# A change to a kernel

A Trainium2 kernel in raw Bass for eight cores. Each change is traced through the code before it is run; then its result is given, and at the end why.

## The inputs

From the reference program:

~~~python
kernel_name = 'mk_perceiver_d1_seqx_r2_bfb7d6'
~~~

The reference program's inputs, by name, type and shape, before any split over the cores:

~~~text
x: float32 [16, 64, 512]
ctx_768: float32 [16, 512, 384]
L0_xattn_Wq: float32 [512, 512]
L0_xattn_bq: float32 [512]
L0_xattn_Wk: float32 [384, 512]
L0_xattn_bk: float32 [512]
L0_xattn_Wv: float32 [384, 512]
L0_xattn_bv: float32 [512]
L0_xattn_Wo: float32 [512, 512]
L0_xattn_bo: float32 [512]
L0_attn_w_qkv: float32 [512, 3072]
L0_attn_w_out: float32 [1024, 512]
L0_attn_b_out: float32 [512]
L0_attn_ln_gamma: float32 [512]
L0_attn_ln_beta: float32 [512]
L0_ffn_W_fc: float32 [2048, 512]
L0_ffn_b_fc: float32 [2048]
L0_ffn_A_fc: float32 [16, 512]
L0_ffn_B_fc: float32 [2048, 16]
L0_ffn_W_proj: float32 [512, 2048]
L0_ffn_b_proj: float32 [512]
L0_ffn_A_proj: float32 [16, 2048]
L0_ffn_B_proj: float32 [512, 16]
~~~

## The kernel

This version passes the check below. Parts that the changes do not touch are left out, as marked.

~~~python
from contextlib import ExitStack
import numpy as np
import concourse.bass as bass
from concourse import mybir
from concourse.alu_op_type import AluOpType as ALU
ACT = mybir.ActivationFunctionType
F32 = mybir.dt.float32
F32R = mybir.dt.float32r
I32 = mybir.dt.int32
X, XY = mybir.AxisListType.X, mybir.AxisListType.XY
CORES = 8
P = 128
DMA = 16
BANK = 512
SBUF_FROM, SBUF_TO = 16512, 229144
B, Q, S, D, C = 2, 64, 512, 512, 384
TOK = B * Q
DC, CC, SC = D // P, C // P, S // P
HEADS, LHEADS, DH = 16, 32, 32
PAIRS = HEADS // 2
INNER = LHEADS * DH
G = INNER // P
F = 2048
FT = F // P
R = 16
LR = 32
SCALE = DH ** -0.5
CLAMP = 10000.0
REST = 1792
RESTS = 14
RING = 6
BY_VECTOR = (0, 6, 10)
VW = DH + 1
BY_SCALAR = 10
NANS = B * PAIRS + RESTS - len(BY_VECTOR)
QMAX = 127.0
MAGIC = 1.5 * 2.0 ** 23
LORA = 2.0
NORM_EPS = (1e-5, 1e-5, 1e-6, 1e-5)
PIECES = (4, 5, 0, 1, 2, 3)
class Arena:
    def __init__(self, nc, at, to):
        self.nc, self.at, self.to = nc, at, to
    def place(self, name, shape, dtype=F32):
        size = 4 * int(np.prod(shape[1:]))
        t = self.nc.alloc_sbuf_tensor_at(name, shape, dtype, offset=self.at)
        self.last = self.at
        self.at += -(-size // 32) * 32
        assert self.at <= self.to, (name, self.at, self.to)
        return t
    def over(self, name, shape, dtype):
        return self.nc.alloc_sbuf_tensor_at(name, shape, dtype, offset=self.last)
def perceiver(nc, a, out):
    with ExitStack() as st:
        def sem(name):
            return st.enter_context(nc.semaphore(name))
        pairs = [st.enter_context(nc.psum_tensor(f"banks{i}", [P, 2, BANK], F32)) for i in range(4)]
        keep = Arena(nc, SBUF_FROM, SBUF_TO)
        place = keep.place
# ... lines 60 to 67 left out
        bq, bk, bv = (col_biases[:, i, :] for i in range(3))
# ... lines 69 to 114 left out
        early = Arena(nc, ffw_at, keep.at)
        wkh, wk_raw = early.place("wkh", [P, CC, D], F32R), early.place("wk_raw", [P, CC, D])
        wkl = early.over("wkl", [P, CC, D], F32R)
        cth, ctl, ctx_raw = [], [], []
        for b in range(B):
            cth.append(early.place(f"cth{b}", [P, CC, S], F32R))
            ctx_raw.append(early.place(f"ctx_raw{b}", [P, CC, S]))
            ctl.append(early.over(f"ctl{b}", [P, CC, S], F32R))
        wvh, wvl = early.place("wvh", [P, CC, D], F32R), early.place("wvl", [P, CC, D], F32R)
        keys = [None, early.place("keys1", [P, PAIRS, S], F32R)]
        uniform_rows = early.place("uniform_rows", [2 * B, D])
        work_at = keep.at
        work_to = SBUF_TO
        cross = Arena(nc, work_at, work_to)
        keys[0] = cross.place("keys0", [P, PAIRS, S], F32R)
        vals = [cross.place(f"vals{b}", [P, SC, HEADS, VW]) for b in range(B)]
        qT = cross.place("qT", [P, DC, TOK])
        at = cross.over("at", [P, DC, B, Q], F32)
        q_high, q_low = (cross.place(n, [P, PAIRS, B, 2 * Q], F32R) for n in ("q_high", "q_low"))
        probs = [cross.place(f"probs{i}", [P, S]) for i in range(2)]
        probsT = [cross.place(f"probsT{i}", [P, S]) for i in range(2)]
        wv_raw = cross.place("wv_raw", [P, CC, D])
        latent = Arena(nc, work_at, work_to)
        wout = latent.place("wout", [P, G, D])
        qkT = latent.place("qkT", [P, 2 * G, TOK])
# ... lines 140 to 145 left out
        U, S_ps, T_ps, O_ps = ([pair[:, i, :] for i in range(2)] for pair in pairs)
# ... lines 147 to 160 left out
        q_ready, bq_scaled, q_biased, q_is_high, q_spread = sem("q_ready"), sem("bq_scaled"), sem("q_biased"), sem("q_is_high"), sem("q_spread")
        unit_ready, k_high, k_low, v_ready = sem("unit_ready"), sem("k_high"), sem("k_low"), sem("v_ready")
        scores_ready, rawmax_ready, max_ready, exp_done, clamped = (sem(n) for n in ("scores_ready", "rawmax_ready", "max_ready", "exp_done", "clamped"))
        turned, pv_ready, sum_inverted, out_taken = (sem(n) for n in ("turned", "pv_ready", "sum_inverted", "out_taken"))
        copied_by_dve, copied_by_act = sem("copied_by_dve"), sem("copied_by_act")
        nan_step, nan_summed = sem("nan_step"), sem("nan_summed")
        uniform_summed, uniform_copied, uniform_turned, uniform_ready, outs_turned, at_biased, at_ready = (sem(n) for n in ("uniform_summed", "uniform_copied", "uniform_turned", "uniform_ready", "outs_turned", "at_biased", "at_ready"))
# ... lines 168 to 176 left out
        u_ready, u_step, u_packed, u_summed = (sem(n) for n in ("u_ready", "u_step", "u_packed", "u_summed"))
        xT_is_high, xT_is_low = sem("xT_is_high"), sem("xT_is_low")
        h_ready, gelu_done, h_turned, h_is_high, h_is_low = (sem(n) for n in ("h_ready", "gelu_done", "h_turned", "h_is_high", "h_is_low"))
        hscale_ready, unscale_ready, unscale_turned = sem("hscale_ready"), sem("unscale_ready"), sem("unscale_turned")
        half_out, z_ready, o_ready = sem("half_out"), sem("z_ready"), sem("o_ready")
        block = st.enter_context(nc.Block())
        UNITS = [(kind, b, u) for b in range(B) for kind in ("keys", "values") for u in range(DC)]
        BESIDE = {0: [6], 1: [7], **{n: [n + 6] for n in range(2, 10)}}
        SEEN_BESIDE_BY_ACT = {1: (2,), 2: (3,), 3: (4,), 4: (5,), 6: (8,), 7: (9,), 8: (12,), 9: (13,)}
        SEEN_BESIDE_BY_DVE = {0: 0, 6: 6, 8: 10}
        WK_PARTS = slice(0, P), slice(P, 2 * P), slice(2 * P, D)
        def own(e):
            return slice(64 * e, 64 * e + 64)
        def unit_bank(w):
            return (U + S_ps)[w] if w < DC else U[w % 2]
        def used_up(w):
            kind, b, u = UNITS[w]
            return (k_low, 2 * (4 * b + u + 1)) if kind == "keys" else (v_ready, 4 * b + u + 1)
        def seen(i):
            pairs_before = sum(i >= v for v in BY_VECTOR)
            if any(i in (v, v + 1) for v in BY_VECTOR):
                return seen_by_dve, pairs_before
            return seen_by_act, i + 1 - 2 * pairs_before
        def turned_copied(n):
            return (copied_by_dve, n + 1) if n < BY_SCALAR else (copied_by_act, n + 1 - BY_SCALAR)
        def output_half(i):
            return slice((1 - i) * D // 2, (2 - i) * D // 2)
        def by_chunk(ap):
            return ap.rearrange("p (c n) -> p c n", c=4)
        def turned_norm(half):
            return norm_banks[half][:, 0:2 * P].rearrange("p (c n) -> p c n", c=2)
        def latent_values(k, b, e):
            to = lvals[b][64 * e:64 * e + 64, 8 * k:8 * k + 8, e, :]
            return to, S_ps[k][64 * b:64 * b + 64, :].rearrange("p (j e d) -> p j e d", j=8, e=2)[:, :, e, :]
        def all_maxima(w):
            return (S_ps[1], S_ps[0])[w][:, 0:P]
        def octet(o):
            return lprobs[:, 4 * (o // 2):4 * (o // 2) + 4, 2 * (o % 2):2 * (o % 2) + 2, :]
        def queries(r):
            return qT[32 * r:32 * r + 32].rearrange("p c (b q) -> p c b q", b=B)
        def placed_queries(t, r, at_rows):
            by_half = t[32 * at_rows:32 * at_rows + 32].rearrange("p (c i) b n -> p c i b n", i=2)
            return by_half[:, :, r // 2, :, (r % 2) * Q:(r % 2 + 1) * Q]
        def high_queries(r, at_rows):
            return placed_queries(q_high, r, at_rows)
        def low_queries(r):
            return placed_queries(q_low, r, r)
        @block.sync
        def _(sp):
            sp.dma_start(wk_raw[:, :, WK_PARTS[0]], a["wk"][:, :, WK_PARTS[0]]).then_inc(wk_loaded[0], DMA)
            for c in range(CC):
                sp.dma_start(ctx_raw[0][:, c, :], a["ctx"][:, 0, c, :]).then_inc(ctx0_loaded[c], DMA)
            for i in (1, 2):
                sp.dma_start(wk_raw[:, :, WK_PARTS[i]], a["wk"][:, :, WK_PARTS[i]]).then_inc(wk_loaded[i], DMA)
            sp.dma_start(resid[:], a["x"]).then_inc(x_loaded, DMA)
            sp.dma_start(col_biases[:], a["col_biases"]).then_inc(cols_loaded, DMA)
            sp.dma_start(wv_raw[:], a["wv"]).then_inc(wv_loaded, DMA)
            sp.dma_start(wq[:], a["wq"]).then_inc(wq_loaded, DMA)
            sp.dma_start(ctx_raw[1][:], a["ctx"][:, 1]).then_inc(ctx1_loaded, DMA)
            for i in range(RESTS):
                if i >= RING:
                    sp.wait_ge(*seen(i - RING))
                sp.dma_start(rest[(i + 2) % RING][:], a["rest"][:, i * REST:(i + 1) * REST]).then_inc(rest_loaded[(i + 2) % RING], DMA)
                if i == 8:
                    sp.dma_start(wo[:], a["wo"]).then_inc(wo_loaded, DMA)
                    sp.dma_start(bo_rows[:], a["bo"].partition_broadcast(P)).then_inc(bo_loaded, DMA)
            for piece, last in zip(PIECES, (9, 9, 11, 12, 13, 13)):
                sp.wait_ge(*seen(last))
                if last > 10:
                    sp.wait_ge(*seen(11))
                sp.dma_start(wqkv[:, piece], a["wqkv"][:, piece]).then_inc(wqkv_loaded[piece], DMA)
            sp.wait_ge(q_ready, 1)
            sp.dma_start(bout_row[:], a["b_out"].unsqueeze(0)).then_inc(rows_loaded, DMA)
            for n, t in (("gamma", gamma_rows), ("beta", beta_rows), ("b_proj", bproj_rows)):
                sp.dma_start(t[:], a[n].partition_broadcast(P)).then_inc(rows_loaded, DMA)
            sp.dma_start(aT_raw[:], a["aT"]).then_inc(lora_loaded, DMA)
            sp.wait_ge(unit_ready, len(UNITS))
            for i in range(4):
                sp.dma_start(wfc_raw[:, i, :], a["wfc"][:, i, :]).then_inc(wfc_loaded[i], DMA)
            sp.wait_ge(scores_ready, B * PAIRS)
            sp.dma_start(wout[:], a["wout"]).then_inc(wout_loaded, DMA)
            sp.wait_ge(piece_ready, 2)
            sp.dma_start(bfc_raw[:], a["b_fc"]).then_inc(bfc_loaded, DMA)
            for i in range(4):
                sp.dma_start(wpj_raw[:, 4 * i:4 * i + 4, 0:D], a["wpj"][:, 4 * i:4 * i + 4, :]).then_inc(wpj_loaded[i], DMA)
            sp.wait_ge(piece_ready, 6)
            sp.dma_start(bpj_raw[:], a["b_pj"]).then_inc(bpj_loaded, DMA)
            for i in range(2):
                sp.wait_ge(o_ready, i + 1)
                cols = output_half(i)
                sp.dma_start(out[:, cols], o_rows[:, cols]).then_inc(stored, DMA)
            sp.wait_ge(stored, 2 * DMA)
        @block.gpsimd
        def _(pool):
            pool.memset(ident[:], 0.0).then_inc(ident_ready, 1)
            pool.wait_ge(ident_ready, 1)
            pool.affine_select(out=ident[:], in_=ident[:], compare_op=ALU.not_equal, fill=1.0, base=0,
                               pattern=[[-1, P]], channel_multiplier=1).then_inc(ident_ready, 1)
            pool.memset(q_high[:].bitcast(F32), 0.0).then_inc(consts_set, 1)
            pool.memset(q_low[:].bitcast(F32), 0.0).then_inc(consts_set, 1)
            pool.memset(power[:], -0.5).then_inc(consts_set, 1)
            pool.memset(lowest[:], -CLAMP).then_inc(consts_set, 1)
            for b in range(B):
                pool.memset(vals[b][:, :, :, DH:VW], 1.0).then_inc(consts_set, 1)
            pool.wait_ge(consts_set, 6)
            def invert_deviation(k):
                pool.wait_ge(eps_added, k + 1)
                pool.tensor_tensor(rstd[:], variance[:], power[:], ALU.pow).then_inc(rstd_ready, 1)
            invert_deviation(0)
            pool.wait_ge(bo_loaded, DMA)
            pool.wait_ge(xn_ready, 2)
            pool.tensor_tensor(resid[:], resid[:], bo_rows[:], ALU.add).then_inc(x_biased, 1)
            invert_deviation(1)
            pool.wait_ge(xn_ready, 4)
            pool.wait_ge(pv_ready, B * PAIRS)
            for b in range(B):
                pool.memset(lvals[b][:], 0.0).then_inc(lvals_zeroed, 1)
            pool.wait_ge(rows_loaded, 4 * DMA)
            pool.tensor_tensor(resid[:], resid[:], beta_rows[:], ALU.add).then_inc(beta_added, 1)
            def lnormalise(o):
                pool.wait_ge(lsum_inverted, o + 1)
                pool.tensor_tensor(octet(o), octet(o), rowsum[o % 2][:].unsqueeze(3).to_broadcast((P, 4, 2, Q)), ALU.mult).then_inc(lnormed, 1)
            def fc_whole(i):
                pool.wait_ge(fc_rounded, i + 1)
                pool.tensor_scalar(wfc[:, i, :], wfc_raw[:, i, :], -MAGIC, 1.0, ALU.add, ALU.mult).then_inc(fc_ready, 1)
            lnormalise(0)
            lnormalise(1)
            fc_whole(0)
            lnormalise(2)
            lnormalise(3)
            fc_whole(1)
            fc_whole(2)
            invert_deviation(2)
            invert_deviation(3)
            pool.wait_ge(xn_ready, 6)
            pool.tensor_tensor(resid[:], resid[:], bproj_rows[:], ALU.add).then_inc(beta_added, 1)
            pool.wait_ge(beta_added, 2)
            pool.wait_ge(bpj_high, 1)
            rows = slice(2 * LR, 3 * LR)
            pool.tensor_tensor(b_pj[rows], bpj_raw[rows], b_pj[rows].bitcast(F32), ALU.subtract).then_inc(bpj_low, 1)
        @block.scalar
        def _(act):
            def see_rest(i):
                k = seen(i)[1]
                act.wait_ge(rest_loaded[(i + 2) % RING], (i // RING + 1) * DMA)
                act.activation(rest[(i + 2) % RING][:], rest[(i + 2) % RING][:], ACT.Copy, scale=0.0,
                               accum_out=nansum[:, B * PAIRS + k - 1:B * PAIRS + k]).then_inc(seen_by_act, 1)
            def unit(w):
                kind, b, u = UNITS[w]
                act.wait_ge(unit_ready, w + 1)
                if kind == "keys":
                    for e in range(2):
                        act.activation(keys[b][own(e), 2 * u + e, :], unit_bank(w)[own(e), :], ACT.Identity, bias=bk[own(e), u:u + 1]).then_inc(k_high, 1)
                else:
                    act.copy(vals[b][:, u, :, 0:DH], unit_bank(w)[:].rearrange("p (h d) -> p h d", h=HEADS)).then_inc(v_ready, 1)
            def take_norm(k):
                for half in range(2):
                    act.wait_ge(xn_turned, 2 * k + half + 1)
                    act.copy(xnT[:, 2 * half:2 * half + 2, :], turned_norm(half)).then_inc(xnT_ready, 1)
            def exponentials(n):
                act.wait_ge(max_ready, n + 1)
                if n >= 2:
                    act.wait_ge(turned, n - 1)
                act.activation(bounds[n % 2][:], lowest[:], ACT.Exp, bias=negmax[n % 2][:])
                act.activation(probs[n % 2][:], S_ps[n % 2][:], ACT.Exp, bias=negmax[n % 2][:],
                               accum_out=nansum[:, n:n + 1]).then_inc(exp_done, 1)
            def high_keys_weights(part):
                act.wait_ge(wk_loaded[part], DMA)
                act.copy(wkh[:, :, WK_PARTS[part]], wk_raw[:, :, WK_PARTS[part]]).then_inc(wk_high, 1)
            high_keys_weights(0)
            for c in range(CC):
# ... lines 348 to 356 left out
            act.wait_ge(wv_loaded, DMA)
            act.copy(wvh[:], wv_raw[:]).then_inc(wv_high, 1)
            act.wait_ge(q_ready, 1)
            act.wait_ge(bq_scaled, 1)
            for m in range(DC):
                act.activation(qT[:, m, :], T_ps[0][:, m * P:(m + 1) * P], ACT.Identity, bias=bqs[:, m:m + 1], scale=SCALE).then_inc(q_biased, 1)
            act.wait_ge(q_biased, DC)
            act.wait_ge(consts_set, 6)
            for r in range(4):
                act.copy(high_queries(r, r), queries(r)).then_inc(q_is_high, 1)
                if r == 1:
                    unit(3)
            unit(4)
            act.wait_ge(ctx1_loaded, DMA)
            for c in range(CC):
                act.activation(cth[1][:, c, :], ctx_raw[1][:, c, :], ACT.Copy, accum_out=ctxsum[:, c, 1:2]).then_inc(ctx_high, 1)
            def copy_turned(n):
                act.wait_ge(turned, n + 1)
                act.wait_ge(pv_ready, n - 1)
                act.copy(probsT[n % 2][:], T_ps[n % 2][:]).then_inc(copied_by_act, 1)
            unit(5)
            for n in range(B * PAIRS):
                exponentials(n)
                if n > BY_SCALAR:
                    copy_turned(n - 1)
                for w in BESIDE.get(n, ()):
                    unit(w)
                for i in SEEN_BESIDE_BY_ACT.get(n, ()):
                    see_rest(i)
            copy_turned(B * PAIRS - 1)
            act.wait_ge(rows_loaded, 4 * DMA)
            act.wait_ge(y_ready, 2)
            act.copy(ones_row[:], ones[0:1, :]).then_inc(bout_split, 1)
            act.copy(bout_high[:], bout_row[:]).then_inc(bout_split, 1)
            take_norm(1)
            def piece(k):
                act.wait_ge(piece_ready, k + 1)
                i = (0, 2, 1, 3)[k]
                act.copy(qkT[:, 4 * i:4 * i + 4, :], by_chunk((S_ps + T_ps)[k][:])).then_inc(piece_copied, 1)
            def values(k):
                act.wait_ge(piece_ready, 5 + k)
                act.wait_ge(lvals_zeroed, B)
                for b, e in ((0, 0), (0, 1), (1, 0), (1, 1)):
                    to, bank = latent_values(k, b, e)
                    act.copy(to, bank).then_inc(lvals_ready, 1)
            def lexp(o):
                act.wait_ge(shifted, o + 1)
                heads = octet(o).rearrange("p g r k -> p g (r k)")
                act.activation(heads, heads, ACT.Exp, scale=SCALE).then_inc(lexp_done, 1)
            def copy_lturned(o):
                act.wait_ge(lturned, o + 1)
                act.copy(lprobsT[:, 4 * o:4 * o + 4, :], by_chunk(T_ps[o % 2][:])).then_inc(lturned_copied, 1)
            def take_louts(half):
                act.wait_ge(lpv_ready, half + 1)
                act.copy(louts[:, 4 * half:4 * half + 4, :], by_chunk(S_ps[half][:])).then_inc(louts_ready, 1)
            def fc_round(i):
                act.activation(wfc_raw[:, i, :], wfc_raw[:, i, :], ACT.Copy, scale=winv[:, 0:1], bias=MAGIC).then_inc(fc_rounded, 1)
            def pj_round(i):
                act.activation(wpj_raw[:, 4 * i:4 * i + 4, 0:D], wpj_raw[:, 4 * i:4 * i + 4, 0:D], ACT.Copy, scale=winv[:, 1:2], bias=MAGIC).then_inc(pj_round_by_act, 1)
            piece(0)
            piece(1)
# ... lines 418 to 437 left out
            act.copy(aT[:, :, 0:R], aT_raw[:, 0:DC]).then_inc(a_high, 1)
            act.copy(wpj[:, :, D:D + R], aT_raw[:, DC:]).then_inc(a_high, 1)
            act.wait_ge(bfc_loaded, DMA)
            for half in range(2):
                act.copy(b_fc[:, half * F // 2:(half + 1) * F // 2], bfc_raw[:, half * F // 2:(half + 1) * F // 2]).then_inc(bfc_high, 1)
            act.wait_ge(bpj_loaded, DMA)
            act.copy(b_pj[:], bpj_raw[:]).then_inc(bpj_high, 1)
            for half in range(2):
                act.wait_ge(xn_turned, 4 + half + 1)
                act.copy(xT_high[:, 2 * half:2 * half + 2, :], turned_norm(half)).then_inc(xT_is_high, 1)
            act.wait_ge(scale_step, 6)
            pj_round(0)
            pj_round(2)
            act.activation(no_use[:], ident[:, 0:1], ACT.Gelu)
            def gelu(k):
                act.wait_ge(h_ready, k + 1)
                act.activation(h_rows[:, k * BANK:(k + 1) * BANK], (U + S_ps)[k][:], ACT.Gelu, scale=hscale[:]).then_inc(gelu_done, 1)
            def high(k):
                act.wait_ge(h_turned, k + 1)
                act.copy(h_high[:, 4 * k:4 * k + 4, :], by_chunk((T_ps + U)[k][:])).then_inc(h_is_high, 1)
            act.wait_ge(hscale_ready, 1)
            gelu(0)
# ... lines 460 to 467 left out
        def _(dve):
            def half_statistics(src, half):
                dve.bn_stats(stats[:, half, :], src).then_inc(half_seen, 1)
            def moments_of_halves(k):
                dve.wait_ge(half_seen, 2 * k + 2)
                dve.bn_aggr(moments[:], stats[:]).then_inc(moments_ready, 1)
                dve.wait_ge(moments_ready, k + 1)
                dve.tensor_scalar(variance[:], moments[:, 1:2], NORM_EPS[k], None, ALU.add).then_inc(eps_added, 1)
            def statistics(k):
                for half in range(2):
# ... lines 478 to 480 left out
            def normalise():
                for half in range(2):
                    cols = slice(half * D // 2, (half + 1) * D // 2)
                    dve.tensor_scalar(xn[:, cols], resid[:, cols], moments[:, 0:1], rstd[:], ALU.subtract, ALU.mult).then_inc(xn_ready, 1)
            def low(dst, raw, high, done):
                dve.tensor_tensor(dst, raw, high.bitcast(F32), ALU.subtract).then_inc(done, 1)
            def unit(w):
                kind, b, u = UNITS[w]
                if kind == "keys":
                    dve.wait_ge(k_high, 2 * (4 * b + u + 1))
                    for e in range(2):
                        dve.scalar_tensor_tensor(keys[b][own(1 - e), 2 * u + e, :], unit_bank(w)[own(e), :], bk[own(e), u:u + 1],
                                                 keys[b][own(e), 2 * u + e, :].bitcast(F32), ALU.add, ALU.subtract).then_inc(k_low, 1)
            def see_rest(i):
                first, second = rest[(i + 2) % RING], rest[(i + 3) % RING]
                k = seen(i)[1]
                for n in (i, i + 1):
                    dve.wait_ge(rest_loaded[(n + 2) % RING], (n // RING + 1) * DMA)
                at_k = NANS - len(BY_VECTOR) + k - 1
                dve.scalar_tensor_tensor(first[:], first[:], 0.0, second[:], ALU.mult, ALU.mult, accum_out=nansum[:, at_k:at_k + 1]).then_inc(seen_by_dve, 1)
            dve.memset(ones[:], 1.0).then_inc(ones_set, 1)
            def low_keys_weights(part):
                dve.wait_ge(wk_high, part + 1)
                low(wkl[:, :, WK_PARTS[part]], wk_raw[:, :, WK_PARTS[part]], wkh[:, :, WK_PARTS[part]], wk_low)
# ... lines 505 to 513 left out
            dve.wait_ge(cols_loaded, DMA)
            dve.tensor_scalar(bqs[:], bq, SCALE, None, ALU.mult).then_inc(bq_scaled, 1)
            unit(0)
            unit(1)
            unit(2)
            dve.wait_ge(wv_high, 1)
            low(wvl[:], wv_raw[:], wvh[:], wv_low)
            for r in range(4):
                dve.wait_ge(q_is_high, r + 1)
                dve.tensor_tensor(low_queries(r), queries(r), high_queries(r, r).bitcast(F32), ALU.subtract).then_inc(q_spread, 1)
                dve.tensor_copy(high_queries(r, r ^ 2), high_queries(r, r).bitcast(F32)).then_inc(q_spread, 1)
                if r == 1:
                    unit(3)
            def maximum(n):
                dve.wait_ge(scores_ready, n + 1)
                dve.tensor_reduce(rawmax[n % 2][:], S_ps[n % 2][:], X, ALU.max, negate=True).then_inc(rawmax_ready, 1)
                dve.wait_ge(rawmax_ready, n + 1)
                if n >= 2:
                    dve.wait_ge(exp_done, n - 1)
                dve.tensor_scalar(negmax[n % 2][:], rawmax[n % 2][:], CLAMP, -CLAMP, ALU.min, ALU.max).then_inc(max_ready, 1)
            def clamp(n):
                dve.wait_ge(exp_done, n + 1)
                dve.tensor_scalar(probs[n % 2][:], probs[n % 2][:], 1.0, bounds[n % 2][:], ALU.min, ALU.max).then_inc(clamped, 1)
            def copy_turned(n):
                dve.wait_ge(turned, n + 1)
                if n >= 2:
                    dve.wait_ge(pv_ready, n - 1)
                dve.tensor_copy(probsT[n % 2][:], T_ps[n % 2][:]).then_inc(copied_by_dve, 1)
            def take_outputs(g):
                b, half = g // 2, g % 2
                dve.wait_ge(pv_ready, 4 * g + 4)
                o = O_ps[g % 2][:, 0:4 * VW].rearrange("p (j d) -> p j d", j=4)
                dve.reciprocal(rsum[:], o[:, :, DH]).then_inc(sum_inverted, 1)
                dve.wait_ge(sum_inverted, g + 1)
                dst = outs[:, b, half * P:(half + 1) * P].rearrange("p (h e) -> p h e", h=4)
                dve.tensor_tensor(dst, o[:, :, 0:DH], rsum[:].unsqueeze(2).to_broadcast((P, 4, DH)), ALU.mult).then_inc(out_taken, 1)
            def bias_outputs(g):
                b, half = g // 2, g % 2
                chunks = slice(2 * half, 2 * half + 2)
                dve.wait_ge(outs_turned, g + 1)
                dve.tensor_tensor(at[:, chunks, b, :], U[b][:, half * P:(half + 1) * P].rearrange("p (k q) -> p k q", k=2),
                                  bv[:, chunks].unsqueeze(2).to_broadcast((P, 2, Q)), ALU.add).then_inc(at_biased, 1)
            def choose(chunks, batches):
                shape = (P, chunks.stop - chunks.start, batches.stop - batches.start, Q)
                dve.copy_predicated(at[:, chunks, batches], T_ps[0][:, 0:1].bitcast(I32).unsqueeze(1).unsqueeze(2).to_broadcast(shape),
                                    uniform[:, chunks, batches].unsqueeze(3).to_broadcast(shape)).then_inc(at_ready, 1)
            N = B * PAIRS
            maximum(0)
            for n in range(N):
                if n + 1 < N:
                    maximum(n + 1)
                if 0 < n <= BY_SCALAR:
                    copy_turned(n - 1)
                clamp(n)
                for w in BESIDE.get(n, ()):
                    unit(w)
                if n == 0:
                    dve.wait_ge(ctx_high, 2 * CC)
                    low(ctl[1][:], ctx_raw[1][:], cth[1][:], ctx_low)
                    dve.tensor_scalar(ctxmean[:], ctxsum[:], 1.0 / S, None, ALU.mult).then_inc(mean_ready, 1)
                    dve.wait_ge(mean_ready, 1)
                    dve.tensor_copy(mean_parts[:, :, 0, :], ctxmean[:]).then_inc(mean_ready, 1)
                    dve.wait_ge(mean_ready, 2)
                    low(mean_parts[:, :, 1, :], ctxmean[:], mean_parts[:, :, 0, :], mean_ready)
                    dve.wait_ge(ident_ready, 2)
                    dve.tensor_tensor(both_parts[:], ident[0:2 * B, 0:B], ident[0:2 * B, B:2 * B], ALU.add).then_inc(mean_ready, 1)
                if n in SEEN_BESIDE_BY_DVE:
                    see_rest(SEEN_BESIDE_BY_DVE[n])
                if n % 4 == 2 and n > 4:
                    take_outputs(n // 4 - 1)
                if n == 12:
                    dve.wait_ge(uniform_summed, 1)
                    dve.tensor_copy(uniform_rows[:], U[0][0:2 * B, :]).then_inc(uniform_copied, 1)
                if n == 14:
                    bias_outputs(0)
                    bias_outputs(1)
                    dve.wait_ge(uniform_turned, 1)
                    dve.tensor_tensor(uniform[:], U[0][:, DC * Q:DC * Q + DC * B].rearrange("p (k b) -> p k b", k=DC), bv.unsqueeze(2).to_broadcast((P, DC, B)), ALU.add).then_inc(uniform_ready, 1)
            dve.wait_ge(exp_done, N)
            dve.wait_ge(seen_by_act, RESTS - 2 * len(BY_VECTOR))
            dve.wait_ge(seen_by_dve, len(BY_VECTOR))
            dve.tensor_tensor(isnan[:], nansum[:], nansum[:], ALU.not_equal).then_inc(nan_step, 1)
            dve.wait_ge(nan_step, 1)
            dve.tensor_reduce(anynan[:], isnan[:], X, ALU.max).then_inc(nan_step, 1)
            bias_outputs(2)
            dve.wait_ge(nan_summed, 1)
# ... lines 600 to 608 left out
            for half in range(2):
                cols = slice(half * D // 2, (half + 1) * D // 2)
                dve.wait_ge(y_ready, half + 1)
                dve.tensor_tensor(resid[:, cols], y_banks[half][:, 0:D // 2], resid[:, cols], ALU.add).then_inc(x_ready, 1)
                dve.wait_ge(x_ready, half + 1)
                half_statistics(resid[:, cols], half)
# ... lines 615 to 619 left out
            def lmaximum(o):
                dve.wait_ge(lscores_ready, o + 1)
                s = lscore_banks[o % 2].rearrange("p r (g k) -> p r g k", g=G)[:, :, 4 * (o // 2):4 * (o // 2) + 4, :]
                dve.tensor_reduce(rowmax[o % 2][:], s, X, ALU.max).then_inc(lmax_ready, 1)
                dve.wait_ge(lmax_ready, o + 1)
                dve.tensor_tensor(octet(o).rearrange("p g r k -> p r g k"), s, rowmax[o % 2][:].unsqueeze(3).to_broadcast((P, 2, 4, Q)), ALU.subtract).then_inc(shifted, 1)
            def lsum(o):
                dve.wait_ge(lexp_done, o + 1)
                if o >= 2:
                    dve.wait_ge(lnormed, o - 1)
                dve.tensor_reduce(rowsum[o % 2][:], octet(o), X, ALU.add).then_inc(lsum_ready, 1)
                dve.wait_ge(lsum_ready, o + 1)
                dve.reciprocal(rowsum[o % 2][:], rowsum[o % 2][:]).then_inc(lsum_inverted, 1)
            def part_max(w, i, raw, loaded, axes=X):
                dve.wait_ge(loaded, DMA)
                dve.tensor_reduce(absmax[:, w, i:i + 1], raw, axes, ALU.max, apply_absolute_value=True).then_inc(part_seen, 1)
            def fc_part(i):
                part_max(0, i, wfc_raw[:, i, :], wfc_loaded[i])
            def fc_last_whole():
                dve.wait_ge(fc_rounded, 4)
                dve.tensor_scalar(wfc[:, 3, :], wfc_raw[:, 3, :], MAGIC, None, ALU.subtract).then_inc(fc_last_ready, 1)
            def pj_round(i):
                dve.tensor_scalar(wpj_raw[:, 4 * i:4 * i + 4, 0:D], wpj_raw[:, 4 * i:4 * i + 4, 0:D], winv[:, 1:2], MAGIC, ALU.mult, ALU.add).then_inc(pj_round_by_dve, 1)
            def pj_whole(i):
                dve.wait_ge((pj_round_by_act, pj_round_by_dve)[i % 2], i // 2 + 1)
                dve.tensor_scalar(wpj[:, 4 * i:4 * i + 4, 0:D], wpj_raw[:, 4 * i:4 * i + 4, 0:D], MAGIC, None, ALU.subtract).then_inc(pj_ready, 1)
            def pj_part(i):
                part_max(1, i, wpj_raw[:, 4 * i:4 * i + 4, 0:D], wpj_loaded[i], XY)
# ... lines 648 to 742 left out
            for i in range(2):
                cols = output_half(i)
                dve.wait_ge(z_ready, i + 1)
                dve.scalar_tensor_tensor(o_rows[:, cols], (S_ps[1], O_ps[1])[i][:, 0:D // 2], wscale[:, 1:2], (o_rows, resid)[i][:, cols], ALU.mult, ALU.add).then_inc(o_ready, 1)
        @block.tensor
        def _(pe):
            def unit(w):
                kind, b, u = UNITS[w]
                if w >= DC:
                    pe.wait_ge(*used_up(w - (DC if w < DC + 2 else 2)))
                cols = slice(u * P, (u + 1) * P)
                if kind == "keys":
                    ops = [(l[:, c, cols], r[:, c, :]) for c in range(CC) for l, r in ((wkh, cth[b]), (wkl, cth[b]), (wkh, ctl[b]))]
                else:
                    ops = [(l[:, c, cols], r[:, c, :]) for c in range(CC) for l, r in ((cth[b], wvh), (cth[b], wvl), (ctl[b], wvh))]
                if w < 3:
                    pe.wait_ge(wk_low, w + 1)
                if w == DC:
                    pe.wait_ge(wv_low, 1)
                if w == 2 * DC:
                    pe.wait_ge(ctx_low, CC + 1)
                for k, (l, r) in enumerate(ops):
                    if w == 0 and k % 3 == 0:
                        pe.wait_ge(ctx_low, k // 3 + 1)
                    mm = pe.matmul(unit_bank(w)[:], l, r, start=(k == 0), stop=(k == len(ops) - 1))
                mm.then_inc(unit_ready, 1)
            def turn_norm(k):
                for half in range(2):
# ... lines 771 to 774 left out
                    mm.then_inc(xn_turned, 1)
            def keep_warm(times, bank=S_ps[1]):
                for _ in range(times):
                    pe.matmul(bank[:, 0:P], ones[:], ones[:], start=True, stop=True)
# ... lines 779 to 787 left out
            for m in range(DC):
                for c in range(DC):
                    mm = pe.matmul(T_ps[0][:, m * P:(m + 1) * P], wq[:, c, m * P:(m + 1) * P], xnT[:, c, :], start=(c == 0), stop=(c == DC - 1))
            mm.then_inc(q_ready, 1)
            unit(3)
            unit(4)
            def scores(n):
                b, j = n // PAIRS, n % PAIRS
                if n < 2:
                    pe.wait_ge(q_spread, 4 * (n + 1))
                    pe.wait_ge(*used_up(n + 2))
                pe.wait_ge(k_low, 2 * (4 * b + j // 2 + 1))
                if n >= 2:
                    pe.wait_ge(exp_done, n - 1)
                pe.matmul(S_ps[n % 2][:], q_high[:, j, b, :], keys[b][:, j, :], start=True, stop=False)
                pe.matmul(S_ps[n % 2][:], q_low[:, j, b, :], keys[b][:, j, :], start=False, stop=True).then_inc(scores_ready, 1)
            def turn_probs(n):
                pe.wait_ge(clamped, n + 1)
                if n >= 2:
                    pe.wait_ge(*turned_copied(n - 2))
                for c in range(SC):
                    mm = pe.transpose(T_ps[n % 2][:, c * P:(c + 1) * P], probs[n % 2][:, c * P:(c + 1) * P], ident[:])
                mm.then_inc(turned, 1)
            def weighted_values(n):
                b, j, g = n // PAIRS, n % PAIRS, n // 4
                pe.wait_ge(*turned_copied(n))
                pe.wait_ge(v_ready, 4 * b + 4)
                if j % 4 == 0 and g >= 2:
                    pe.wait_ge(out_taken, g - 1)
                for c in range(SC):
                    for e in range(2):
                        head = vals[b][:, c].rearrange("p (g e j) d -> p g j e d", g=2, e=2)[:, j // 4, j % 4, e]
                        mm = pe.matmul(O_ps[g % 2][own(e), (j % 4) * VW:(j % 4 + 1) * VW], probsT[n % 2][:, c * P + e * Q:c * P + (e + 1) * Q], head,
                                       start=(c == 0), stop=(c == SC - 1))
                mm.then_inc(pv_ready, 1)
            def turn_outputs(g):
                b, half = g // 2, g % 2
                pe.wait_ge(out_taken, g + 1)
                pe.transpose(U[b][:, half * P:(half + 1) * P], outs[:, b, half * P:(half + 1) * P], ident[:]).then_inc(outs_turned, 1)
            def uniform_values(c):
                pe.wait_ge(mean_ready, 4)
                pe.wait_ge(*used_up(len(UNITS) - 2))
                for wv in (wvh, wvl):
                    mm = pe.matmul(U[0][0:2 * B, :], mean_parts[:, c].rearrange("p i b -> p (i b)"), wv[:, c, :], start=(c == 0 and wv is wvh), stop=(c == CC - 1 and wv is wvl))
                if c == CC - 1:
                    mm.then_inc(uniform_summed, 1)
            def turn_uniform():
                pe.wait_ge(uniform_copied, 1)
                for k in range(DC):
                    mm = pe.matmul(U[0][:, DC * Q + k * B:DC * Q + (k + 1) * B], uniform_rows[:, k * P:(k + 1) * P], both_parts[:], start=True, stop=True)
                mm.then_inc(uniform_turned, 1)
            def project_attention(half, chunks):
                for k in chunks:
                    mm = pe.matmul(y_banks[half][:, 0:D // 2], at[:, k].rearrange("p b q -> p (b q)"), wo[:, k, half * D // 2:(half + 1) * D // 2], start=(k == 0), stop=(k == DC - 1))
                    if k == DC - 1:
                        mm.then_inc(y_ready, 1)
            N = B * PAIRS
            scores(0)
            unit(5)
            for n in range(N):
                if n + 1 < N:
                    scores(n + 1)
                for w in BESIDE.get(n, ()):
                    unit(w)
                if n >= 13:
                    pe.wait_ge(*used_up(len(UNITS) - 1))
                    keep_warm(1, U[1])
                if n >= 1:
                    turn_probs(n - 1)
                if n >= 2:
                    weighted_values(n - 2)
                if 10 <= n < 10 + CC:
                    uniform_values(n - 10)
                if n == 13:
                    turn_uniform()
                    turn_outputs(0)
                    turn_outputs(1)
            turn_probs(N - 1)
            weighted_values(N - 2)
            turn_outputs(2)
            pe.wait_ge(nan_step, 2)
            pe.matmul(T_ps[0][:, 0:1], ones[:], anynan[:], start=True, stop=True).then_inc(nan_summed, 1)
            weighted_values(N - 1)
            pe.wait_ge(wo_loaded, DMA)
# ... lines 872 to 881 left out
            def piece(k):
                pe.wait_ge(wqkv_loaded[PIECES[k]], DMA)
                for m in range(4):
# ... lines 885 to 888 left out
                    if m == 3:
                        mm.then_inc(piece_ready, 1)
            def values(k, beside=None):
                pe.wait_ge(wqkv_loaded[PIECES[4 + k]], DMA)
                pe.wait_ge(piece_copied, k + 1)
# ... lines 894 to 912 left out
            def turn_maxima(w):
                pe.wait_ge(max_spread, w + 1)
                pe.matmul(all_maxima(w), ones[:], spread_max[:], start=True, stop=True).then_inc(allmax_turned, 1)
            def turn_lprobs(o):
                pe.wait_ge(lnormed, o + 1)
# ... lines 918 to 1004 left out
            def output_lora(half):
                bank = (S_ps[1], O_ps[1])[half]
                pe.matmul(bank[:, 0:D // 2], u_pj[:], b_pj[:, output_half(half)], start=(half == 0), stop=True).then_inc(z_ready, 1)
# ... lines 1008 to 1041 left out
SHAPES = {
# ... lines 1043 to 1047 left out
def chunks(w):
    return np.ascontiguousarray(w.reshape(-1, P, w.shape[1]).transpose(1, 0, 2))
def by_pair_group(v):
    return v.reshape(2, 4, 2, DH, *v.shape[1:]).swapaxes(1, 2).reshape(v.shape)
# ... lines 1052 to 1056 left out
def three_times(rows):
    padded = np.zeros((3, LR, rows.shape[1]), rows.dtype)
    padded[:, :len(rows)] = rows
    return padded.reshape(3 * LR, -1)
def columns(v):
    return v.reshape(DC, P).T
def kernel(x, ctx_768, L0_xattn_Wq, L0_xattn_bq, L0_xattn_Wk, L0_xattn_bk, L0_xattn_Wv, L0_xattn_bv, L0_xattn_Wo, L0_xattn_bo,
# ... lines 1064 to 1082 left out
    for core in range(CORES):
        own = slice(core * B, (core + 1) * B)
# ... lines 1085 to 1092 left out
    args = {name: nc.dram_tensor(f"{name}_dram", shape, F32, kind="ExternalInput").ap() for name, shape in SHAPES.items()}
    out = nc.dram_tensor("out_dram", (P, D), F32, kind="ExternalOutput").ap()
# ... lines 1095 to 1098 left out
~~~

## The check

Each version is built for the chip and then run in the instruction-level simulator with its race detector on. The run must end, and the outputs must be finite and agree with the reference within bounds. A version can fail by a data race, a semaphore race, a deadlock, NaN or inf, wrong values, a read of memory that it has not written, or a refusal by the build. The simulator fills memory that was never written with NaN and refuses most reads of bytes that still belong to an earlier tile. The race detector takes semaphore waits and drains, with what follows from them, as order. Queue order serves between TensorE's matmuls and transposes, except in the row-tile case below; on another engine it does not order a compute instruction's write after an earlier compute instruction's read, whatever the distance. It also counts as data races, when nothing orders them, two engines on one PSUM bank and 32-partition quadrant, reads included; two matmuls from different row tiles of one tiling mode into one bank and quadrant; and two Pool instructions in which different Q7 cores both read or both write the same 16 partitions, the cores being counted from each operand's start partition. A wait on an engine's compute instruction covers its earlier compute instructions. Most reads of SBUF or PSUM bytes last written under another tensor's name are refused, padding included.

## Change 1, to the kernel above

~~~diff
--- before.py
+++ after.py
@@ -31,7 +31,7 @@
 RING = 6
 BY_VECTOR = (0, 6, 10)
 VW = DH + 1
-BY_SCALAR = 10
+BY_SCALAR = (8, 10, 12, 14)
 NANS = B * PAIRS + RESTS - len(BY_VECTOR)
 QMAX = 127.0
 MAGIC = 1.5 * 2.0 ** 23
@@ -121,16 +121,16 @@
             ctx_raw.append(early.place(f"ctx_raw{b}", [P, CC, S]))
             ctl.append(early.over(f"ctl{b}", [P, CC, S], F32R))
         wvh, wvl = early.place("wvh", [P, CC, D], F32R), early.place("wvl", [P, CC, D], F32R)
-        keys = [None, early.place("keys1", [P, PAIRS, S], F32R)]
+        k_highs, k_lows = ([None, early.place(f"{n}1", [P, DC, S], F32R)] for n in ("k_highs", "k_lows"))
         uniform_rows = early.place("uniform_rows", [2 * B, D])
         work_at = keep.at
         work_to = SBUF_TO
         cross = Arena(nc, work_at, work_to)
-        keys[0] = cross.place("keys0", [P, PAIRS, S], F32R)
+        k_highs[0], k_lows[0] = (cross.place(f"{n}0", [P, DC, S], F32R) for n in ("k_highs", "k_lows"))
         vals = [cross.place(f"vals{b}", [P, SC, HEADS, VW]) for b in range(B)]
         qT = cross.place("qT", [P, DC, TOK])
         at = cross.over("at", [P, DC, B, Q], F32)
-        q_high, q_low = (cross.place(n, [P, PAIRS, B, 2 * Q], F32R) for n in ("q_high", "q_low"))
+        q_high, q_low = (cross.place(n, [P, DC, B, 2 * Q], F32R) for n in ("q_high", "q_low"))
         probs = [cross.place(f"probs{i}", [P, S]) for i in range(2)]
         probsT = [cross.place(f"probsT{i}", [P, S]) for i in range(2)]
         wv_raw = cross.place("wv_raw", [P, CC, D])
@@ -180,10 +180,12 @@
         hscale_ready, unscale_ready, unscale_turned = sem("hscale_ready"), sem("unscale_ready"), sem("unscale_turned")
         half_out, z_ready, o_ready = sem("half_out"), sem("z_ready"), sem("o_ready")
         block = st.enter_context(nc.Block())
-        UNITS = [(kind, b, u) for b in range(B) for kind in ("keys", "values") for u in range(DC)]
-        BESIDE = {0: [6], 1: [7], **{n: [n + 6] for n in range(2, 10)}}
-        SEEN_BESIDE_BY_ACT = {1: (2,), 2: (3,), 3: (4,), 4: (5,), 6: (8,), 7: (9,), 8: (12,), 9: (13,)}
-        SEEN_BESIDE_BY_DVE = {0: 0, 6: 6, 8: 10}
+        UNITS = [(kind, 0, u) for kind in ("keys", "values") for u in range(DC)]
+        UNITS += [("keys", 1, 0), ("keys", 1, 1)] + [("values", 1, u) for u in range(DC)] + [("keys", 1, 2), ("keys", 1, 3)]
+        TURNS = B * DC
+        BESIDE = {0: (5, 6), 1: (7, 8), 2: (9, 10), 3: (11, 12), 4: (13,), 5: (14,), 6: (15,)}
+        SEEN_BESIDE_BY_ACT = {1: (2, 3), 2: (4, 5), 3: (8,), 4: (9,), 6: (12,), 7: (13,)}
+        SEEN_BESIDE_BY_DVE = {0: 0, 3: 6, 5: 10}
         WK_PARTS = slice(0, P), slice(P, 2 * P), slice(2 * P, D)
         def own(e):
             return slice(64 * e, 64 * e + 64)
@@ -191,14 +193,15 @@
             return (U + S_ps)[w] if w < DC else U[w % 2]
         def used_up(w):
             kind, b, u = UNITS[w]
-            return (k_low, 2 * (4 * b + u + 1)) if kind == "keys" else (v_ready, 4 * b + u + 1)
+            return (k_low if kind == "keys" else v_ready), 4 * b + u + 1
         def seen(i):
             pairs_before = sum(i >= v for v in BY_VECTOR)
             if any(i in (v, v + 1) for v in BY_VECTOR):
                 return seen_by_dve, pairs_before
             return seen_by_act, i + 1 - 2 * pairs_before
         def turned_copied(n):
-            return (copied_by_dve, n + 1) if n < BY_SCALAR else (copied_by_act, n + 1 - BY_SCALAR)
+            by_act = sum(m <= n for m in BY_SCALAR)
+            return (copied_by_act, by_act) if n in BY_SCALAR else (copied_by_dve, n + 1 - by_act)
         def output_half(i):
             return slice((1 - i) * D // 2, (2 - i) * D // 2)
         def by_chunk(ap):
@@ -214,13 +217,8 @@
             return lprobs[:, 4 * (o // 2):4 * (o // 2) + 4, 2 * (o % 2):2 * (o % 2) + 2, :]
         def queries(r):
             return qT[32 * r:32 * r + 32].rearrange("p c (b q) -> p c b q", b=B)
-        def placed_queries(t, r, at_rows):
-            by_half = t[32 * at_rows:32 * at_rows + 32].rearrange("p (c i) b n -> p c i b n", i=2)
-            return by_half[:, :, r // 2, :, (r % 2) * Q:(r % 2 + 1) * Q]
-        def high_queries(r, at_rows):
-            return placed_queries(q_high, r, at_rows)
-        def low_queries(r):
-            return placed_queries(q_low, r, r)
+        def placed_queries(t, r):
+            return t[32 * r:32 * r + 32, :, :, (r % 2) * Q:(r % 2 + 1) * Q]
         @block.sync
         def _(sp):
             sp.dma_start(wk_raw[:, :, WK_PARTS[0]], a["wk"][:, :, WK_PARTS[0]]).then_inc(wk_loaded[0], DMA)
@@ -325,8 +323,7 @@
                 kind, b, u = UNITS[w]
                 act.wait_ge(unit_ready, w + 1)
                 if kind == "keys":
-                    for e in range(2):
-                        act.activation(keys[b][own(e), 2 * u + e, :], unit_bank(w)[own(e), :], ACT.Identity, bias=bk[own(e), u:u + 1]).then_inc(k_high, 1)
+                    act.activation(k_highs[b][:, u, :], unit_bank(w)[:], ACT.Identity, bias=bk[:, u:u + 1]).then_inc(k_high, 1)
                 else:
                     act.copy(vals[b][:, u, :, 0:DH], unit_bank(w)[:].rearrange("p (h d) -> p h d", h=HEADS)).then_inc(v_ready, 1)
             def take_norm(k):
@@ -363,7 +360,7 @@
             act.wait_ge(q_biased, DC)
             act.wait_ge(consts_set, 6)
             for r in range(4):
-                act.copy(high_queries(r, r), queries(r)).then_inc(q_is_high, 1)
+                act.copy(placed_queries(q_high, r), queries(r)).then_inc(q_is_high, 1)
                 if r == 1:
                     unit(3)
             unit(4)
@@ -374,16 +371,18 @@
                 act.wait_ge(turned, n + 1)
                 act.wait_ge(pv_ready, n - 1)
                 act.copy(probsT[n % 2][:], T_ps[n % 2][:]).then_inc(copied_by_act, 1)
-            unit(5)
-            for n in range(B * PAIRS):
-                exponentials(n)
-                if n > BY_SCALAR:
-                    copy_turned(n - 1)
-                for w in BESIDE.get(n, ()):
-                    unit(w)
-                for i in SEEN_BESIDE_BY_ACT.get(n, ()):
-                    see_rest(i)
-            copy_turned(B * PAIRS - 1)
+            for t in range(TURNS):
+                if 2 * t - 2 in BY_SCALAR:
+                    copy_turned(2 * t - 2)
+                exponentials(2 * t)
+                exponentials(2 * t + 1)
+                units, seen_here = BESIDE.get(t, ()), SEEN_BESIDE_BY_ACT.get(t, ())
+                for k in range(2):
+                    if k < len(units):
+                        unit(units[k])
+                    if k < len(seen_here):
+                        see_rest(seen_here[k])
+            copy_turned(B * PAIRS - 2)
             act.wait_ge(rows_loaded, 4 * DMA)
             act.wait_ge(y_ready, 2)
             act.copy(ones_row[:], ones[0:1, :]).then_inc(bout_split, 1)
@@ -487,10 +486,8 @@
             def unit(w):
                 kind, b, u = UNITS[w]
                 if kind == "keys":
-                    dve.wait_ge(k_high, 2 * (4 * b + u + 1))
-                    for e in range(2):
-                        dve.scalar_tensor_tensor(keys[b][own(1 - e), 2 * u + e, :], unit_bank(w)[own(e), :], bk[own(e), u:u + 1],
-                                                 keys[b][own(e), 2 * u + e, :].bitcast(F32), ALU.add, ALU.subtract).then_inc(k_low, 1)
+                    dve.wait_ge(k_high, 4 * b + u + 1)
+                    dve.scalar_tensor_tensor(k_lows[b][:, u, :], unit_bank(w)[:], bk[:, u:u + 1], k_highs[b][:, u, :].bitcast(F32), ALU.add, ALU.subtract).then_inc(k_low, 1)
             def see_rest(i):
                 first, second = rest[(i + 2) % RING], rest[(i + 3) % RING]
                 k = seen(i)[1]
@@ -520,8 +517,7 @@
             low(wvl[:], wv_raw[:], wvh[:], wv_low)
             for r in range(4):
                 dve.wait_ge(q_is_high, r + 1)
-                dve.tensor_tensor(low_queries(r), queries(r), high_queries(r, r).bitcast(F32), ALU.subtract).then_inc(q_spread, 1)
-                dve.tensor_copy(high_queries(r, r ^ 2), high_queries(r, r).bitcast(F32)).then_inc(q_spread, 1)
+                dve.tensor_tensor(placed_queries(q_low, r), queries(r), placed_queries(q_high, r).bitcast(F32), ALU.subtract).then_inc(q_spread, 1)
                 if r == 1:
                     unit(3)
             def maximum(n):
@@ -558,16 +554,17 @@
                 dve.copy_predicated(at[:, chunks, batches], T_ps[0][:, 0:1].bitcast(I32).unsqueeze(1).unsqueeze(2).to_broadcast(shape),
                                     uniform[:, chunks, batches].unsqueeze(3).to_broadcast(shape)).then_inc(at_ready, 1)
             N = B * PAIRS
-            maximum(0)
-            for n in range(N):
-                if n + 1 < N:
-                    maximum(n + 1)
-                if 0 < n <= BY_SCALAR:
-                    copy_turned(n - 1)
-                clamp(n)
-                for w in BESIDE.get(n, ()):
+            for t in range(TURNS):
+                maximum(2 * t)
+                maximum(2 * t + 1)
+                for n in (2 * t - 2, 2 * t - 1):
+                    if n >= 0 and n not in BY_SCALAR:
+                        copy_turned(n)
+                clamp(2 * t)
+                clamp(2 * t + 1)
+                for w in BESIDE.get(t, ())[:1]:
                     unit(w)
-                if n == 0:
+                if t == 0:
                     dve.wait_ge(ctx_high, 2 * CC)
                     low(ctl[1][:], ctx_raw[1][:], cth[1][:], ctx_low)
                     dve.tensor_scalar(ctxmean[:], ctxsum[:], 1.0 / S, None, ALU.mult).then_inc(mean_ready, 1)
@@ -577,18 +574,20 @@
                     low(mean_parts[:, :, 1, :], ctxmean[:], mean_parts[:, :, 0, :], mean_ready)
                     dve.wait_ge(ident_ready, 2)
                     dve.tensor_tensor(both_parts[:], ident[0:2 * B, 0:B], ident[0:2 * B, B:2 * B], ALU.add).then_inc(mean_ready, 1)
-                if n in SEEN_BESIDE_BY_DVE:
-                    see_rest(SEEN_BESIDE_BY_DVE[n])
-                if n % 4 == 2 and n > 4:
-                    take_outputs(n // 4 - 1)
-                if n == 12:
+                if t in SEEN_BESIDE_BY_DVE:
+                    see_rest(SEEN_BESIDE_BY_DVE[t])
+                if t in (3, 5, 7):
+                    take_outputs((t - 3) // 2)
+                for w in BESIDE.get(t, ())[1:]:
+                    unit(w)
+                if t == 7:
                     dve.wait_ge(uniform_summed, 1)
                     dve.tensor_copy(uniform_rows[:], U[0][0:2 * B, :]).then_inc(uniform_copied, 1)
-                if n == 14:
                     bias_outputs(0)
                     bias_outputs(1)
                     dve.wait_ge(uniform_turned, 1)
                     dve.tensor_tensor(uniform[:], U[0][:, DC * Q:DC * Q + DC * B].rearrange("p (k b) -> p k b", k=DC), bv.unsqueeze(2).to_broadcast((P, DC, B)), ALU.add).then_inc(uniform_ready, 1)
+            copy_turned(N - 1)
             dve.wait_ge(exp_done, N)
             dve.wait_ge(seen_by_act, RESTS - 2 * len(BY_VECTOR))
             dve.wait_ge(seen_by_dve, len(BY_VECTOR))
@@ -791,16 +790,20 @@
             mm.then_inc(q_ready, 1)
             unit(3)
             unit(4)
-            def scores(n):
-                b, j = n // PAIRS, n % PAIRS
-                if n < 2:
-                    pe.wait_ge(q_spread, 4 * (n + 1))
-                    pe.wait_ge(*used_up(n + 2))
-                pe.wait_ge(k_low, 2 * (4 * b + j // 2 + 1))
-                if n >= 2:
-                    pe.wait_ge(exp_done, n - 1)
-                pe.matmul(S_ps[n % 2][:], q_high[:, j, b, :], keys[b][:, j, :], start=True, stop=False)
-                pe.matmul(S_ps[n % 2][:], q_low[:, j, b, :], keys[b][:, j, :], start=False, stop=True).then_inc(scores_ready, 1)
+            def scores(t):
+                b, u = t // DC, t % DC
+                pe.wait_ge(k_low, t + 1)
+                if t == 0:
+                    pe.wait_ge(q_spread, 4)
+                    for w in (2, 3):
+                        pe.wait_ge(*used_up(w))
+                else:
+                    pe.wait_ge(exp_done, 2 * t)
+                for k, (q_part, k_part) in enumerate(((q_high, k_highs), (q_high, k_lows), (q_low, k_highs))):
+                    for e in range(2):
+                        mm = pe.matmul(S_ps[e][:], q_part[own(e), u, b, :], k_part[b][own(e), u, :], start=(k == 0), stop=(k == 2))
+                        if k == 2:
+                            mm.then_inc(scores_ready, 1)
             def turn_probs(n):
                 pe.wait_ge(clamped, n + 1)
                 if n >= 2:
@@ -842,26 +845,28 @@
                     if k == DC - 1:
                         mm.then_inc(y_ready, 1)
             N = B * PAIRS
-            scores(0)
-            unit(5)
-            for n in range(N):
-                if n + 1 < N:
-                    scores(n + 1)
-                for w in BESIDE.get(n, ()):
+            for t in range(TURNS):
+                scores(t)
+                units = BESIDE.get(t, ())
+                if t >= 1:
+                    turn_probs(2 * t - 2)
+                    turn_probs(2 * t - 1)
+                for w in units[:1]:
                     unit(w)
-                if n >= 13:
+                if t >= 1:
+                    weighted_values(2 * t - 2)
+                    weighted_values(2 * t - 1)
+                for w in units[1:]:
+                    unit(w)
+                if t == 6:
+                    for c in range(CC):
+                        uniform_values(c)
+                if t == 7:
+                    turn_uniform()
                     pe.wait_ge(*used_up(len(UNITS) - 1))
-                    keep_warm(1, U[1])
-                if n >= 1:
-                    turn_probs(n - 1)
-                if n >= 2:
-                    weighted_values(n - 2)
-                if 10 <= n < 10 + CC:
-                    uniform_values(n - 10)
-                if n == 13:
-                    turn_uniform()
                     turn_outputs(0)
                     turn_outputs(1)
+            turn_probs(N - 2)
             turn_probs(N - 1)
             weighted_values(N - 2)
             turn_outputs(2)
~~~

### Trace

1. The diff in order.
   - `BY_SCALAR` becomes the tuple (8, 10, 12, 14).
   - `keys` is split into `k_highs`/`k_lows`, [P, DC, S] each; `q_high`/`q_low` halve to [P, DC, B, 2Q].
   - `UNITS`, `BESIDE` and both `SEEN_*` tables are reordered around `TURNS` = 8.
   - `used_up` counts one `k_low` per unit; `turned_copied` counts by tuple.
   - `placed_queries` is simplified; ACT and DVE key units become one instruction over 128 partitions.
   - The ACT loop, DVE loop and PE loop go by turns t; `scores(t)` uses 64-row tiles into S_ps[0] and S_ps[1].
   - Uniform work, `turn_outputs` and `bias_outputs` move to t = 6 and 7; `keep_warm(1, U[1])` goes.

2. Space. `keys0` was 8·512·4 = 16384 B; two tiles of 8192 B replace it, and likewise in `early`. `q_high` and `q_low` shrink from 8192 to 4096 B each. `at` is still placed `over` `qT`, the last placed tile there. No growth. Lines 140 to 145 (latent tiles) are left out, so their overlap with shifted tiles is not judged.

3. Query layout. `t[32 * r:32 * r + 32, :, :, (r % 2) * Q:...]` and `queries(r)` are both [32, 4, 2, 64]. Rows 64e to 64e+63 hold r = 2e in columns 0–63 and r = 2e+1 in 64–127, zeros elsewhere from the Pool memsets. ACT waits `consts_set` 6 and DVE reaches `q_low` through `q_is_high`. Pair j = 2u+e lands in S_ps[e], and n = 2t+e has n % 2 = e. The three products are high·high, high·low, low·high: arithmetic holds.

4. Are row tiles mixed in one bank? `q_part[own(e)]` starts at partition 0 or 64, output `S_ps[e]`; row tile 0 writes only S_ps[0] and row tile 64 only S_ps[1]. `start` is at k = 0 for each bank. The Trainium skill's PSUM page makes the `first_mm` clearing per bank, so the interleaved groups do not clear one another.

5. Units. Order: 0–3 keys b0, 4–7 values b0, 8–9 keys b1, 10–13 values b1, 14–15 keys b1. `w == 2 * DC` = 8 is still the first b1 unit and waits `ctx_low`. `k_low` runs 1..8 in DVE order 0,1,2,3,8,9,14,15; `v_ready` in ACT order 4–7, 10–13. U[w % 2]: unit 10 waits `used_up(8)` = k_low 5, unit 14 waits v_ready 7, unit 15 v_ready 8. `k_low` implies `k_high`, since DVE waits it. `scores(t)` needs k_low t+1 = 4b+u+1. These agree.

6. Does the turn order deadlock? t = 0: `scores(0)` needs q_spread 4 and k_low 4, both before the loops. t = 1: turn_probs(0), (1), unit(7), then weighted(0) needs copy_turned(0) on DVE, which follows only maximum(2), (3), and v_ready 4 from ACT unit(7) after exp 2, 3; closed. ACT unit(8) waits PE's unit(8), which follows weighted(1); DVE's copies do not depend on ACT's unit(8). t = 5: ACT copy_turned(8) needs turned 9, from PE after scores(5), which needs exp_done 10 from ACT's t = 4. weighted(8) needs out_taken 1 from DVE t = 3. t = 7: exp 15 needs turned 14, issued before weighted(12). No cycle.

7. `turned_copied`: 8→(act,1), 9→(dve,9), 10→(act,2), 15→(dve,12). DVE copies 0–7, 9, 11, 13, 15 = 12. ACT copies 8, 10, 12 at t = 5, 6, 7 and 14 after the loop. Agrees.

8. Rests. ACT order 2,3,4,5,8,9,12,13 gives seen counts 1..8; DVE 0, 6, 10 gives 1..3. DMA 12 waits seen(6), DVE t = 3, before ACT t = 6. Closed.

9. Is `rsum` overwritten safely? take_outputs(1) at t = 5 follows clamp(8)'s wait on exp_done 9, which ACT gave after max_ready 9, a DVE instruction later than out_taken 1. Ordered. `negmax`, `rawmax` and `bounds` follow similarly through exp_done and turned.

10. U[0] at t = 6. `uniform_values` waits `used_up(14)` = k_low 7, so unit 14 in U[0] is read. DVE's copy to `uniform_rows` waits uniform_summed, and `turn_uniform` waits uniform_copied. Closed.

11. U[0] at t = 7. PE issues `turn_uniform()`, a wait for k_low 8, `turn_outputs(0)`, `turn_outputs(1)`. For g = 0 and g = 1, b = 0, so both transposes write `U[0]`, columns 0–127 and 128–255: one bank, all four quadrants. DVE, after `uniform_copied`, runs `bias_outputs(0)`: `dve.wait_ge(outs_turned, g + 1)`, so a count of 1, then reads `U[0][:, 0:128]`. Does anything make DVE wait for the second transpose first?

12. A count of 1 comes from turn_outputs(0) alone. turn_outputs(1) itself waits only out_taken 2, met since t = 5, so nothing holds it behind DVE's read either. DVE's last waits on PE before that are scores_ready 16, turned 14, pv_ready 12, uniform_summed: PE gives all of these before turn_outputs(1). `scores(7)` heads the turn.

13. In the code before the change, the transposes stood at n = 13, and DVE at n = 14 first ran `maximum(15)`, waiting scores_ready 16, given by `scores(15)` which PE issued at its n = 14, behind both transposes. That cover has gone with the move: now `scores(7)` precedes them. Disjoint columns do not help: the skill's PSUM page says TensorE writing and VectorE reading one bank and quadrant collide whatever columns they use.

14. The later reads close: bias_outputs(1) waits 2, and the `uniform` read follows it. bias_outputs(2) reads U[1], with g = 3 left out of the printed lines.

15. Weighing. No printed line points to a build refusal, and steps 5 to 8 found no hang. The uncovered pair, PE writing U[0] for g = 1 against DVE reading U[0] for g = 0, is unordered on every schedule, so a detector that goes by waits should report it. The forecast is a data race by PSUM bank conflict in U[0] at the last turn.

Verdict before the run: it fails with a data race (chance of passing: 5 in 100).

### Result

The version failed with a data race.

~~~text
PsumBankConflict: PSUM bank conflict (core 0): DVE READ(banks0) and the earlier PE WRITE(banks0) both use PSUM bank 0, partitions 0-31, and nothing orders them: the earlier instruction is PE instruction #401 and engine DVE is only synchronized with PE instructions through #400.
Prior Instruction I-1486 :  PE Matmult wait:S[out_taken]>=2 out=[dt.float32@banks0_set+128:[[1024, 128], [1, 128]]] in=[dt.float32@ident_50_set:[[128, 128], [1, 128]], dt.float32@outs_53_set+128:[[512, 128], [1, 128]]] start_tensor_calc=True stop_tensor_calc=True is_transpose=True tile_size=(128, 128) tile_position=(0, 0)  update:S[outs_turned]++1
Current Instruction I-766 : DVE TensorTensor wait:S[outs_turned]>=1 out=[dt.float32@at_145_set:[[512, 128], [128, 2], [1, 64]]] in=[dt.float32@banks0_set:[[1024, 128], [1, 128]], dt.float32@col_biases_56_set+8:[[12, 128], [1, 2], [0, 64]]] op=AluOpType.add  update:S[at_biased]++1
~~~

## Trying a fix

Steps 11 to 13 found this fault. PE instruction #401 is the transpose of `turn_outputs(1)`, waiting `out_taken` 2 and writing banks0 from column 128; DVE's `bias_outputs(0)`, at `outs_turned` 1, is synchronized only through #400. A repair must make that first read wait for both transposes.

~~~diff
--- before.py
+++ after.py
@@ -547,5 +547,5 @@
                 b, half = g // 2, g % 2
                 chunks = slice(2 * half, 2 * half + 2)
-                dve.wait_ge(outs_turned, g + 1)
+                dve.wait_ge(outs_turned, max(g + 1, 2))
                 dve.tensor_tensor(at[:, chunks, b, :], U[b][:, half * P:(half + 1) * P].rearrange("p (k q) -> p k q", k=2),
                                   bv[:, chunks].unsqueeze(2).to_broadcast((P, 2, Q)), ALU.add).then_inc(at_biased, 1)
~~~

For g = 0 the wait becomes 2, so both transposes into U[0] are complete before either DVE read; counts for the other groups stay. Beyond what the first transpose already needs, the second needs only `out_taken` 2, given at t = 5; `k_low` 8, given at t = 6, and `uniform_copied` precede the reads on DVE, so the higher count adds no cycle. The remaining risk is a second fault at the shifted latent tiles or the left-out tail, which the first race may have hidden. Chance of passing: 84 in 100.

The patched version passed the check.

The run confirms that a first wait for both transposes removes the reported conflict, and that no other checked fault shows; it was not run on a chip. The patch cures the fault. It gives up the overlap of DVE's g = 0 addition with `turn_outputs(1)`, which was the conflict itself, and keeps the turn order. The statement before the run that a repair must make the first read wait for both transposes is too strict: by the printed code, the opposite order would serve too, with PE waiting for `at_biased` 1 before `turn_outputs(1)`. That version was not run.

## Why change 1 failed

The check requires order between two engines on one bank and quadrant. Before the change, DVE's `maximum(15)` waited for `scores(15)`, issued behind both transposes, so a count of 1 sufficed.

On a chip, the Trainium skill's PSUM page measures an overlapping TensorE write and VectorE read of one bank and quadrant as `PSUM_COLLISION` with wrong data. Here the overlap depends on timing; this kernel on a chip is not run.

The trace in hindsight. The forecast before the first run was right, and steps 11 to 13 decided it.

Step 6 overstates twice. "which follows only maximum(2), (3)": DVE's queue also puts turn 0 before `copy_turned(0)`, with its clamps, the ctx_high wait and `see_rest(0)`, and the copy waits for turned 1. "DVE's copies do not depend on ACT's unit(8)" holds for copies 0 and 1; `copy_turned(2)` stands behind DVE's unit(8), which waits for k_high 5. Neither makes a cycle.

Step 14 left `turn_outputs(3)` to left-out lines, and step 2 left the latent tiles open; the patched version shows no fault there in the simulator.

To carry over. When a change moves PE writes behind the matmul whose semaphore a DVE reader waits for, check that each PE write to the PSUM bank and quadrants it reads is still ordered: before the read, by the reader's own wait or one that its queue passed earlier, or after the read, by a wait on PE. Different columns do not separate them.
